# A change to a kernel

A Trainium2 kernel in raw Bass. Each change is traced through the code before it is run; then its result is given, and at the end why.

## The inputs

From the reference program:

~~~python
kernel_name = 'mk_decoder_preln_d2_seqx_r8_5aea9e'
~~~

The reference program's inputs, by name, type and shape:

~~~text
x: float32 [4, 256, 512]
ctx_4096: float32 [4, 64, 512]
mask_1x1xSxS2_ff0: float32 [1, 1, 256, 64]
L0_attn_Wq: float32 [512, 4096]
L0_attn_bq: float32 [4096]
L0_attn_Wk: float32 [512, 4096]
L0_attn_bk: float32 [4096]
L0_attn_Wv: float32 [512, 4096]
L0_attn_bv: float32 [4096]
L0_attn_Wo: float32 [4096, 512]
L0_attn_bo: float32 [512]
L0_attn_gq: float32 [128]
L0_attn_gk: float32 [128]
L0_xattn_q_proj_w: float32 [4096, 512]
L0_xattn_k_proj_w: float32 [1024, 512]
L0_xattn_v_proj_w: float32 [1024, 512]
L0_xattn_o_proj_w: float32 [512, 4096]
L0_xattn_q_norm_w: float32 [128]
L0_xattn_k_norm_w: float32 [128]
L0_ffn_gate_w: float32 [512, 8]
L0_ffn_expert_w: float32 [8, 512, 512]
L1_attn_wq: float32 [512, 512]
L1_attn_bq: float32 [512]
L1_attn_wk: float32 [512, 512]
L1_attn_bk: float32 [512]
L1_attn_wv: float32 [512, 512]
L1_attn_bv: float32 [512]
L1_attn_wl: float32 [512, 512]
L1_attn_bl: float32 [512]
L1_xattn_Wq: float32 [1536, 512]
L1_xattn_Wk: float32 [384, 512]
L1_xattn_Wv: float32 [384, 512]
L1_xattn_Wo: float32 [512, 1536]
L1_ffn_W_base: float32 [512, 512]
L1_ffn_b_base: float32 [512]
L1_ffn_W_gate: float32 [8, 512]
L1_ffn_A: float32 [8, 16, 512]
L1_ffn_B: float32 [8, 512, 16]
~~~

## The kernel

This version passes the check below. Parts that the changes do not touch are left out, as marked.

~~~python
from contextlib import ExitStack
import concourse.bass as bass
from concourse import mybir
F32 = mybir.dt.float32
F32R = mybir.dt.float32r
U32 = mybir.dt.uint32
ALU = mybir.AluOpType
ACT = mybir.ActivationFunctionType
AX = mybir.AxisListType
ds = bass.ds
P = 128
B, SEQ, D = 4, 256, 512
T = B * SEQ
TC = T // P
KC = D // P
CTX = 64
LN_EPS = 1e-5
QC = SEQ // P
HG = 4
RING = 2
class Core:
    def __init__(self, nc, ctx):
# ... lines 23 to 41 left out
        self.proj = [bank(f"proj{i}") for i in range(RING)]
# ... lines 43 to 53 left out
class Norm:
    def __init__(self, core, bias=None, bias_loaded=None, pair=None, column=lambda i: i * P):
# ... lines 56 to 66 left out
    def vector(self, dve, after=lambda i: None):
# ... lines 68 to 72 left out
        def add_bias(i):
# ... lines 74 to 76 left out
            dve.tensor_tensor(c.x[:, i, :], c.x[:, i, :], self.bias, ALU.add)
# ... lines 78 to 92 left out
    def gpsimd(self, pool):
        c, n0 = self.c, self.n0
        for i in range(TC):
            pool.wait_ge(self.mean_ready, n0 + i + 1)
            pool.tensor_scalar(c.shift[:, i:i + 1], c.mv[:, i, 0:1], -1.0, None, ALU.mult)
            pool.tensor_scalar(c.vareps[:, i:i + 1], c.mv[:, i, 1:2], LN_EPS, None, ALU.add)\
# ... lines 99 to 105 left out
    def tensor(self, pe, after=lambda i: None):
# ... lines 107 to 116 left out
    def scalar(self, act, after=lambda i: None):
        c, n0 = self.c, self.n0
        hT, ready = (self.pair.hi, self.hi_ready) if self.pair else (c.hT, self.hT_ready)
        for i in range(TC + 1):
# ... lines 121 to 126 left out
            if i >= 1:
                act.wait_ge(self.turned, n0 + i)
                act.copy(hT[:, :, self.columns(i - 1)],
                         c.turn[(i - 1) % 2][:].rearrange("p (k t) -> p k t", k=KC)).then_inc(ready, 1)
                after(i - 1)
def self_attention(nc, core, io, name, eps):
    HPG = 2
    GROUPS = 32 // HPG
    W = HPG * P
# ... lines 136 to 140 left out
    PROJ = []
# ... lines 142 to 144 left out
    TURNS = []
    for c in range(TC):
        TURNS += [("qk", c - 2)] * (c >= 2)
        TURNS += [("probs", s - 2) for s in (2 * c, 2 * c + 1) if s >= 2]
    TURNS += [("probs", UNITS - 2), ("probs", UNITS - 1), ("qk", TC - 2), ("qk", TC - 1)]
    with ExitStack() as ctx:
        sb = lambda n, shape: ctx.enter_context(nc.sbuf_tensor(f"{name}_{n}", shape, F32))
        sem = lambda n: core.hold.enter_context(nc.semaphore(f"{name}_{n}"))
# ... lines 153 to 161 left out
        tok = sb("tok", [P, 3, 2 * W])
# ... lines 163 to 171 left out
        core.h = probs[:].rearrange("p (a b) k -> p a (b k)", a=2)
# ... lines 173 to 190 left out
        proj_free = sem("proj_free")
# ... lines 192 to 197 left out
        turn_free = sem("turn_free")
# ... lines 199 to 210 left out
        proj_base = lambda k: 2 * TC + k * 3 * TC if not isinstance(k, int) or k >= 0 else 0
        def proj_use(k, what, project, attend):
            order = [u for u in PROJ if (u[0] == "out" and attend) or (u[0] != "out" and project)]
            n = order.index(what)
            return proj_base(k) + n, core.proj[n % 2]
        def turn_use(k, what, project, attend):
            order = [t for t in TURNS if (t[0] == "qk" and project) or (t[0] == "probs" and attend)]
            n = order.index(what)
            base = TC + k * len(TURNS) if not isinstance(k, int) or k >= 0 else 0
# ... lines 220 to 228 left out
        with nc.Block() as block:
            @block.sync
            def _(sp):
# ... lines 232 to 250 left out
                def loads(k, par, more_w, more_bias):
                    if more_bias:
                        sp.wait_ge(proj_free, proj_base(k) + RING)
# ... lines 254 to 269 left out
            def _(pool):
# ... lines 271 to 277 left out
                def iteration(k, par, project, attend, split):
                    for c in range(TC):
                        if project:
                            n = (k + 1) * TC + c
                            pool.wait_ge(ss_ready, n + 1)
                            pool.tensor_tensor(ms[:, c % 2, :], ss[:, c % 2, :], epsilon[:], ALU.add)\
# ... lines 284 to 296 left out
            def _(dve):
                dve.wait_ge(x_loaded, 32)
                dve.sem_inc(proj_free, RING)
                dve.sem_inc(outp_free, RING)
# ... lines 301 to 310 left out
                def normalise(k, c):
                    dve.wait_ge(rms_ready, (k + 1) * TC + c + 1)
                    t = tok[:, c % 3, :].rearrange("p (h d) -> p h d", d=P)
                    dve.tensor_tensor(t, t, rms[:, c % 2, :].unsqueeze(2).broadcast_to([P, 2 * HPG, P]),
                                      ALU.mult).then_inc(qk_normed, 1)
                def divide(k, s):
                    dve.wait_ge(score_free, k * UNITS + s + 1 + RING)
                    dve.reciprocal(rsum[:, s % 4:s % 4 + 1], sums[:, s % 4:s % 4 + 1]).then_inc(rsum_ready, 1)
                    dve.wait_ge(rsum_ready, k * UNITS + s + 1)
                    dve.tensor_scalar(probs[:, s % 4, :], probs[:, s % 4, :], rsum[:, s % 4:s % 4 + 1], None,
                                      ALU.mult).then_inc(probs_ready, 1)
                def out_lo(k, u):
                    b, h, _ = unit(2 * u)
                    dve.wait_ge(out_hi_ready, k * OUTS + u + 1)
                    at = slice(b * SEQ, (b + 1) * SEQ)
                    dve.tensor_tensor(outT.lo[:, h, at], core.outp[u % 2][:, 0:SEQ],
# ... lines 327 to 332 stand in the diff
                            if c == 0:
                                dve.wait_ge(bias_loaded[1 - par], 48 * bias_round(k, par))
                            n, bank = proj_use(k, ("qk", c), project, attend)
                            dve.wait_ge(proj_ready, n + 1)
                            dve.tensor_tensor(tok[:, c % 3, :], bank[:, :], bias[:, 1 - par, 0:2 * W],
                                              ALU.add).then_inc(proj_free, 1)
                            n, bank = proj_use(k, ("v", c), project, attend)
                            dve.wait_ge(proj_ready, n + 1)
                            dve.tensor_tensor(v[:, 1 - par, c, :], bank[:, 0:W],
                                              bias[:, 1 - par, 2 * W:3 * W], ALU.add).then_inc(proj_free, 1)
                            dve.wait_ge(sq_ready, (k + 1) * TC + c + 1)
                            dve.tensor_reduce(ss[:, c % 2, :], sq[:].rearrange("p (h d) -> p h d", d=P),
                                              AX.X, ALU.add).then_inc(ss_ready, 1)
                            if c >= 1:
# ... lines 347 to 353 stand in the diff
                                                  AX.X, ALU.max, negate=True).then_inc(max_ready, 1)
                                if s >= 5 and s % 2 == 1:
                                    out_lo(k, (s - 5) // 2)
                    if attend:
                        divide(k, UNITS - 1)
# ... lines 359 to 367 left out
                def add_out(k, i, project):
                    n, bank = proj_use(k, ("out", i), project, True)
                    dve.wait_ge(proj_ready, n + 1)
                    dve.tensor_tensor(core.x[:, i, :], bank[:, :], core.x[:, i, :], ALU.add).then_inc(proj_free, 1)
                def bias_round(k, par):
                    if isinstance(k, int):
# ... lines 374 to 377 left out
            def _(act):
                act.sem_inc(turn_free, RING)
                act.sem_inc(score_free, RING)
                def split_w(g, par, piece):
                    if piece == 0:
                        act.wait_ge(raw_loaded, (g + 1) * 48)
                    act.copy(w.hi[:, par, piece, :], raw[:, piece, :]).then_inc(w_hi_ready, 1)
                def qk_out(k, c, par, project, attend):
# ... lines 386 to 390 left out
                    act.copy(kT[:, 1 - par, :, at], kk).then_inc(turn_free, 1)
                def probs_out(k, s, project, attend):
# ... lines 393 to 395 left out
                    act.copy(probsT[:, s // QC % 2, :, qc * P:(qc + 1) * P],
                             core.turn[bank][:, 0:SEQ].rearrange("p (k t) -> p k t", t=P)).then_inc(turn_free, 1)
                def out_hi(k, u):
                    b, h, _ = unit(2 * u)
                    act.wait_ge(outp_ready, k * OUTS + u + 1)
                    act.copy(outT.hi[:, h, b * SEQ:(b + 1) * SEQ], core.outp[u % 2][:, 0:SEQ])\
                        .then_inc(out_hi_ready, 1)
                def iteration(k, par, project, attend, split):
                    for c in range(TC):
                        if project:
                            n, _ = proj_use(k, ("qk", c), project, attend)
                            act.wait_ge(proj_free, n + 1 + RING)
                            if not (isinstance(k, int) and k < 0 and c == 0):
                                act.wait_ge(ss_ready, (k + 1) * TC + c)
                            act.activation(sq[:], tok[:, c % 3, :], ACT.Square,
                                           scale=float(P) ** -0.5).then_inc(sq_ready, 1)
                            if c >= 2:
                                qk_out(k, c - 2, par, project, attend)
                        if attend:
# ... lines 415 to 426 stand in the diff
                            act.wait_ge(raw_o_loaded, (k + 1) * 16)
                            act.copy(wo.hi[:], raw_o[:]).then_inc(wo_hi_ready, 1)
                    if attend:
                        probs_out(k, UNITS - 2, project, attend)
                        out_hi(k, OUTS - 2)
                        probs_out(k, UNITS - 1, project, attend)
                        out_hi(k, OUTS - 1)
# ... lines 434 to 440 left out
            def _(pe):
                def project_chunk(k, c, par, project, attend):
                    at = slice(c * P, (c + 1) * P)
                    for what, cols in (("qk", slice(0, 2 * W)), ("v", slice(2 * W, 3 * W))):
                        n, bank = proj_use(k, (what, c), project, attend)
                        pe.wait_ge(proj_free, n + 1)
# ... lines 447 to 452 left out
                def qk_turn(k, c, project, attend):
                    n, bank = turn_use(k, ("qk", c), project, attend)
                    pe.wait_ge(qk_normed, (k + 1) * TC + c + 1)
                    pe.wait_ge(turn_free, n + 1)
                    for h in range(2 * HPG):
                        last = pe.transpose(core.turn[bank][:, h * P:(h + 1) * P],
                                            tok[:, c % 3, h * P:(h + 1) * P], core.ident[:])
# ... lines 460 to 466 left out
                def probs_turn(k, s, project, attend):
                    n, bank = turn_use(k, ("probs", s), project, attend)
                    pe.wait_ge(probs_ready, k * UNITS + s + 1)
                    pe.wait_ge(turn_free, n + 1)
# ... lines 471 to 474 left out
                def weigh(k, u, par, project, attend):
                    b, h, _ = unit(2 * u)
                    n, _ = turn_use(k, ("probs", 2 * u + 1), project, attend)
                    pe.wait_ge(turn_free, n + 1 + RING)
# ... lines 479 to 483 left out
                def output(k, i, project):
# ... lines 485 to 489 left out
                    pe.wait_ge(proj_free, n + 1)
# ... lines 491 to 495 left out
                def iteration(k, par, project, attend, split):
                    if project:
                        pe.wait_ge(w_ready, (k + 2) * PIECES)
                    for c in range(TC):
# ... lines 500 to 503 left out
                        if attend:
                            if c == 0:
                                pe.wait_ge(turn_free, turn_base(k) + RING)
                                pe.wait_ge(proj_free, proj_base(k) + RING)
# ... lines 508 to 528 left out
                def turn_base(k):
                    return TC + k * len(TURNS)
# ... lines 531 to 533 left out
def context_attention(nc, core, io, name, eps):
    GROUPS = 8
    W = HG * P
    KCH = B * CTX // P
    ITEMS = KCH + TC
    ROWS = B * QC
    PIECES = KC
    FIRST_W = range(2, 2 + PIECES)
    SCORES = {2 * h: h for h in range(HG)}
    PROBS = {2 * h + 2: h for h in range(HG)}
    WEIGH = {2 * h + 3: h for h in range(HG)}
    TURNS = []
    for c in range(ITEMS):
        TURNS += [("item", c - 2)] * (c >= 2)
        TURNS += [("probs", PROBS[c])] if c in PROBS else []
    TURNS += [("item", ITEMS - 2), ("item", ITEMS - 1)]
    with ExitStack() as ctx:
        sb = lambda n, shape: ctx.enter_context(nc.sbuf_tensor(f"{name}_{n}", shape, F32))
        sem = lambda n: core.hold.enter_context(nc.semaphore(f"{name}_{n}"))
# ... lines 553 to 562 left out
        tok = sb("tok", [P, 3, W])
# ... lines 564 to 571 left out
        logits = sb("logits", [P, ROWS * CTX])
        exps = sb("exps", [P, 2, ROWS * CTX])
        core.h = exps
# ... lines 575 to 586 left out
        wo_loaded = sem("wo_loaded")
        w_hi_ready = sem("w_hi_ready")
        w_ready = sem("w_ready")
        wo_hi_ready = sem("wo_hi_ready")
        wo_ready = sem("wo_ready")
        proj_ready = sem("proj_ready")
        proj_free = sem("proj_free")
        sq_ready = sem("sq_ready")
        ss_ready = sem("ss_ready")
        ms_ready = sem("ms_ready")
        rms_ready = sem("rms_ready")
        normed = sem("normed")
        turn_ready = sem("turn_ready")
        turn_free = sem("turn_free")
# ... lines 601 to 603 left out
        shifted_ready = sem("shifted_ready")
        exps_ready = sem("exps_ready")
# ... lines 606 to 615 left out
        proj_base = lambda k: ITEMS + k * (ITEMS + TC) if not isinstance(k, int) or k >= 0 else 0
        out_use = lambda k, i, project: proj_base(k) + (ITEMS if project else 0) + i
        def turn_use(k, what, project, attend):
            order = [t for t in TURNS if (t[0] == "item" and project) or (t[0] == "probs" and attend)]
            n = order.index(what)
            base = ITEMS + k * len(TURNS) if not isinstance(k, int) or k >= 0 else 0
# ... lines 622 to 629 left out
        with nc.Block() as block:
# ... lines 631 to 658 left out
            def _(pool):
# ... lines 660 to 667 left out
                def iteration(k, par, project, attend, split):
                    for c in range(ITEMS):
                        if project:
                            n, hs = (k + 1) * ITEMS + c, heads(c)
                            pool.wait_ge(ss_ready, n + 1)
                            pool.tensor_tensor(ms[:, c % 2, 0:hs], ss[:, c % 2, 0:hs], epsilon[:, 0:hs], ALU.add)\
                                .then_inc(ms_ready, 1)
                            pool.wait_ge(ms_ready, n + 1)
                            pool.tensor_tensor(rms[:, c % 2, 0:hs], ms[:, c % 2, 0:hs], core.neg_half[:, 0:hs],
# ... lines 677 to 680 left out
                                               ALU.subtract).then_inc(wo_ready, 1)
                    if split:
                        split_w(k + 2, range(PIECES if attend else PIECES // 2))
                all_iterations(pool, iteration)
            @block.vector
            def _(dve):
                rows = lambda a: a.rearrange("p (r k) -> p r k", k=CTX)
                each = lambda a: a.unsqueeze(2).broadcast_to([P, ROWS, CTX])
                def lower_w(g, piece):
                    dve.wait_ge(w_hi_ready, g * PIECES + piece + 1)
                    dve.tensor_tensor(w.lo[:, piece, :], raw[:, piece, :], w.hi[:, piece, :].bitcast(F32),
                                      ALU.subtract).then_inc(w_ready, 1)
# ... lines 693 to 704 left out
                def normalise(k, c):
                    hs = heads(c)
                    dve.wait_ge(rms_ready, (k + 1) * ITEMS + c + 1)
                    t = tok[:, c % 3, 0:hs * P].rearrange("p (h d) -> p h d", d=P)
                    dve.tensor_tensor(t, t, rms[:, c % 2, 0:hs].unsqueeze(2).broadcast_to([P, hs, P]),
                                      ALU.mult).then_inc(normed, 1)
                def shift(k, h):
                    s = h % 2
                    dve.wait_ge(score_ready, k * HG + h + 1)
                    dve.tensor_tensor(logits[:], core.score[s][:, :],
                                      mask[:].rearrange("p a q b k -> p (a q b k)"), ALU.add).then_inc(score_free, 1)
                    dve.wait_ge(score_free, k * HG + h + 1 + RING)
                    dve.tensor_reduce(top[:, s, :], rows(logits[:]), AX.X, ALU.max).then_inc(max_ready, 1)
                    dve.wait_ge(max_ready, k * HG + h + 1)
                    dve.tensor_tensor(rows(logits[:]), rows(logits[:]), each(top[:, s, :]),
                                      ALU.subtract).then_inc(shifted_ready, 1)
                def divide(k, h):
                    s = h % 2
                    dve.wait_ge(exps_ready, k * HG + h + 1)
                    dve.tensor_reduce(total[:, s, :], rows(exps[:, s, :]), AX.X, ALU.add).then_inc(total_ready, 1)
                    dve.wait_ge(total_ready, k * HG + h + 1)
                    dve.reciprocal(total[:, s, :], total[:, s, :]).then_inc(rsum_ready, 1)
                    dve.wait_ge(rsum_ready, k * HG + h + 1)
                    dve.tensor_tensor(rows(exps[:, s, :]), rows(exps[:, s, :]), each(total[:, s, :]),
                                      ALU.mult).then_inc(probs_ready, 1)
# ... lines 730 to 736 left out
                def iteration(k, par, project, attend, split):
                    for c in range(ITEMS):
                        if project:
                            hs = heads(c)
                            dve.wait_ge(sq_ready, (k + 1) * ITEMS + c + 1)
                            dve.tensor_reduce(ss[:, c % 2, 0:hs], sq[:, 0:hs * P].rearrange("p (h d) -> p h d", d=P),
                                              AX.X, ALU.add).then_inc(ss_ready, 1)
                            if c >= 1:
                                normalise(k, c - 1)
                        if attend:
                            if c in SCORES:
                                shift(k, SCORES[c])
                            if c - 1 in SCORES:
                                divide(k, SCORES[c - 1])
                            if c in WEIGH:
                                out_lo(k, WEIGH[c])
                    if project:
                        normalise(k, ITEMS - 1)
                    if not attend:
                        for piece in range(PIECES // 2, PIECES):
                            lower_w(1, piece)
                    if attend:
                        for i in range(TC):
                            dve.wait_ge(proj_ready, out_use(k, i, project) + 1)
                            dve.tensor_tensor(core.x[:, i, :], core.proj[i % 2][:, :], core.x[:, i, :],
                                              ALU.add).then_inc(proj_free, 1)
                all_iterations(dve, iteration)
            @block.scalar
            def _(act):
                act.sem_inc(turn_free, RING)
                act.sem_inc(score_free, RING)
                act.sem_inc(proj_free, RING)
                act.sem_inc(outp_free, 1)
                def split_w(g, pieces=range(PIECES)):
                    if pieces[0] == 0:
                        act.wait_ge(w_loaded, (g + 1) * 48)
                    for piece in pieces:
                        act.copy(w.hi[:, piece, :], raw[:, piece, :]).then_inc(w_hi_ready, 1)
                def item_out(k, c, par):
                    act.wait_ge(proj_ready, proj_base(k) + c + 1)
                    hs = heads(c)
                    if c < KCH:
                        act.copy(v[:, 1 - par, c, :], core.proj[c % 2][:, P:2 * P])
                    act.copy(tok[:, c % 3, 0:hs * P], core.proj[c % 2][:, 0:hs * P]).then_inc(proj_free, 1)
                    act.wait_ge(proj_free, proj_base(k) + c + 1 + RING)
                    if not (isinstance(k, int) and k < 0 and c == 0):
                        act.wait_ge(ss_ready, (k + 1) * ITEMS + c)
                    act.activation(sq[:, 0:hs * P], tok[:, c % 3, 0:hs * P], ACT.Square,
                                   scale=float(P) ** -0.5).then_inc(sq_ready, 1)
                def turn_out(k, c, par, project, attend):
                    n, bank = turn_use(k, ("item", c), project, attend)
                    act.wait_ge(turn_ready, n + 1)
                    if c < KCH:
                        ins = act.copy(kT[:, 1 - par, c * P:(c + 1) * P], core.turn[bank][:, 0:P])
# ... lines 791 to 794 left out
                    ins.then_inc(turn_free, 1)
                def iteration(k, par, project, attend, split):
                    for c in range(ITEMS):
# ... lines 798 to 801 left out
                        if attend and c < HG:
                            if c == 0:
                                act.wait_ge(proj_ready, proj_base(k))
# ... lines 805 to 820 stand in the diff
                                hi = outT.hi[:, h, :].rearrange("p (a b t) -> p a b t", a=B // 2, b=2)
                                for b in range(2):
                                    last = act.copy(hi[:, :, b, :], core.outp[b][:, :].rearrange("p (a t) -> p a t", t=SEQ))
                                last.then_inc(out_hi_ready, 1)
                    if project:
                        for c in (ITEMS - 2, ITEMS - 1):
# ... lines 827 to 829 left out
                def first_split(i):
                    if i == FIRST_W[0] - 1:
                        act.wait_ge(ctx_loaded, 16)
                        act.copy(ctxT.hi[:], raw_ctx).then_inc(ctx_hi_ready, 1)
                    if i in FIRST_W:
                        split_w(0, [FIRST_W.index(i)])
                norm.scalar(act, first_split)
                act.wait_ge(gain_ready, 1)
                all_iterations(act, iteration)
            @block.tensor
            def _(pe):
                def project_item(k, c):
                    pe.wait_ge(proj_free, proj_base(k) + c + 1)
                    src, i, cols = (ctxT, c, slice(W, W + 2 * P)) if c < KCH else (hT, c - KCH, slice(0, W))
                    at = slice(i * P, (i + 1) * P)
                    for j in range(KC):
                        last = product(pe, core.proj[c % 2][:, 0:cols.stop - cols.start], src.hi[:, j, at],
                                       src.lo[:, j, at], w.hi[:, j, cols], w.lo[:, j, cols],
                                       start=(j == 0), stop=(j == KC - 1))
                    last.then_inc(proj_ready, 1)
                def turn_item(k, c, project, attend):
                    n, bank = turn_use(k, ("item", c), project, attend)
                    pe.wait_ge(normed, (k + 1) * ITEMS + c + 1)
                    pe.wait_ge(turn_free, n + 1)
                    for h in range(heads(c)):
                        last = pe.transpose(core.turn[bank][:, h * P:(h + 1) * P],
                                            tok[:, c % 3, h * P:(h + 1) * P], core.ident[:])
                    last.then_inc(turn_ready, 1)
# ... lines 858 to 866 left out
                def turn_probs(k, h, project, attend):
                    n, bank = turn_use(k, ("probs", h), project, attend)
                    pe.wait_ge(probs_ready, k * HG + h + 1)
                    pe.wait_ge(turn_free, n + 1)
                    for a in range(B // 2 * QC):
                        last = pe.transpose(core.turn[bank][:, a * P:(a + 1) * P],
                                            exps[:, h % 2, a * P:(a + 1) * P], core.ident[:])
                    last.then_inc(turn_ready, 1)
                def weigh(k, h, par, project, attend):
                    n, _ = turn_use(k, ("probs", h), project, attend)
                    pe.wait_ge(turn_free, n + 1 + RING)
# ... lines 878 to 881 left out
                                         v[rows, par, b // 2, :], turned[rows, b // 2, :],
                                         start=True, stop=True)
                    last.then_inc(outp_ready, 1)
                def output(k, i, project):
                    if i == 0:
                        pe.wait_ge(wo_ready, (k + 1) * HG)
                    pe.wait_ge(proj_free, out_use(k, i, project) + 1)
                    at = slice(i * P, (i + 1) * P)
                    for h in range(HG):
                        if i == 0:
                            pe.wait_ge(outp_free, k * HG + h + 2)
                        last = product(pe, core.proj[i % 2][:, :], outT.hi[:, h, at], outT.lo[:, h, at],
# ... lines 894 to 902 stand in the diff
                        if project:
                            project_item(k, c)
# ... lines 905 to 921 stand in the diff
                            output(k, i, project)
                norm.tensor(pe)
                pe.wait_ge(norm.hT_ready, norm.hT_done)
                pe.wait_ge(ctx_ready, 1)
                all_iterations(pe, iteration)
def latent_attention(nc, core, io, name):
# ... lines 928 to 930 left out
    W = HG * DH
# ... lines 932 to 939 left out
    PROJ = [("q", *Q_STEPS[c]) for c in sorted(Q_STEPS)] + TAIL + [("out", i) for i in range(TC)]
    FIRST = [("v", i) for i in range(TC)] + [("vc", b) for b in range(B)] + [("k", b) for b in range(B)] \
        + [("q", h, i) for h in range(HG) for i in range(HALVES)]
    with ExitStack() as ctx:
        sb = lambda n, shape: ctx.enter_context(nc.sbuf_tensor(f"{name}_{n}", shape, F32))
        sem = lambda n: core.hold.enter_context(nc.semaphore(f"{name}_{n}"))
# ... lines 946 to 958 left out
        core.h = probs[:].rearrange("p a k -> p (a k)")[:, 0:2 * D].rearrange("p (a d) -> p a d", a=2)
# ... lines 960 to 975 left out
        proj_free = sem("proj_free")
        vg_ready = sem("vg_ready")
        turn_ready = sem("turn_ready")
        turn_free = sem("turn_free")
# ... lines 980 to 994 left out
        first = lambda k: isinstance(k, int) and k < 0
        proj_base = lambda k: 0 if first(k) else len(FIRST) + k * len(PROJ)
# ... lines 997 to 1001 left out
        def proj_use(k, what, project):
            n = order_of(k, project).index(what)
            return proj_base(k) + n, core.proj[n % 2]
# ... lines 1005 to 1016 left out
        with nc.Block() as block:
# ... lines 1018 to 1063 left out
            def _(dve):
                dve.sem_inc(proj_free, RING)
                dve.sem_inc(outp_free, RING)
# ... lines 1067 to 1076 left out
                def copy_values(what):
# ... lines 1078 to 1080 left out
                    dve.tensor_copy(out, bank[0:P if what[0] == "v" else CTX, 0:W]).then_inc(proj_free, 1)
                def proj_lo(k, what):
# ... lines 1083 to 1091 left out
                    ins.then_inc(proj_free, 1)
                def divide(k, s):
                    dve.wait_ge(score_free, k * UNITS + s + 1 + RING)
                    dve.reciprocal(rsum[:, s % 4:s % 4 + 1], sums[:, s % 4:s % 4 + 1]).then_inc(rsum_ready, 1)
                    dve.wait_ge(rsum_ready, k * UNITS + s + 1)
                    dve.tensor_scalar(probs[:, s % 4, :], probs[:, s % 4, :], rsum[:, s % 4:s % 4 + 1], None,
                                      ALU.mult).then_inc(probs_ready, 1)
# ... lines 1099 to 1104 left out
                def iteration(k, project, attend, split):
# ... lines 1106 to 1114 left out
                    for c in range(STEPS):
                        if project and c in Q_STEPS:
                            proj_lo(k, ("q", *Q_STEPS[c]))
                        for s in range(c * PER_STEP, (c + 1) * PER_STEP):
# ... lines 1119 to 1121 left out
                            if s >= 1:
                                divide(k, s - 1)
                            if s >= 5 and s % 2 == 1:
                                out_lo(k, (s - 5) // 2)
                    divide(k, UNITS - 1)
# ... lines 1127 to 1135 left out
                    for i in range(TC):
                        n, bank = proj_use(k, ("out", i), project)
                        dve.wait_ge(proj_ready, n + 1)
                        dve.tensor_tensor(core.x[:, i, :], bank[:, :], core.x[:, i, :], ALU.add)\
                            .then_inc(proj_free, 1)
                all_iterations(dve, iteration)
            @block.scalar
            def _(act):
                act.sem_inc(turn_free, RING)
                act.sem_inc(score_free, RING)
                def proj_hi(k, what):
# ... lines 1147 to 1149 left out
                    if what[0] == "k":
                        ins = act.copy(hi, src)
# ... lines 1152 to 1154 left out
                def split_w(loads, cols):
                    act.wait_ge(w_loaded, 16 + loads * 32)
                    act.copy(w.hi[:, :, cols], raw[:, :, cols]).then_inc(w_hi_ready, 1)
                def probs_out(k, s):
                    act.wait_ge(turn_ready, k * UNITS + s + 1)
                    qc, u, bank = s % QC, s // QC, core.turn[s % 2]
                    act.copy(probsT[:, u % 2, 0:2, qc * P:(qc + 1) * P],
                             bank[:, 0:2 * P].rearrange("p (k t) -> p k t", t=P))
                    act.copy(probsT[0:CTX, u % 2, 2, qc * P:(qc + 1) * P], bank[0:CTX, 2 * P:3 * P])\
                        .then_inc(turn_free, 1)
                def out_hi(k, u):
                    h, b, _ = unit(2 * u)
                    act.wait_ge(outp_ready, k * OUTS + u + 1)
                    act.copy(outT.hi[:, h, b * SEQ:(b + 1) * SEQ], core.outp[u % 2][0:DH, 0:SEQ])\
                        .then_inc(out_hi_ready, 1)
                def iteration(k, project, attend, split):
# ... lines 1171 to 1176 left out
                    else:
                        for c in range(STEPS):
                            if project and c in Q_STEPS:
                                proj_hi(k, ("q", *Q_STEPS[c]))
                            if c in WO_STEPS:
                                h = WO_STEPS[c]
                                if h == 0:
                                    act.wait_ge(proj_ready, proj_base(k))
                                if h % 2 == 0:
                                    act.wait_ge(wo_loaded, (k * 2 + h // 2 + 1) * 16)
                                act.copy(wo.hi[:, h, :], raw_o[0:DH, h % 2, :]).then_inc(wo_hi_ready, 1)
                            for s in range(c * PER_STEP, (c + 1) * PER_STEP):
# ... lines 1189 to 1191 left out
                                act.activation(probs[:, s % 4, :], core.score[s % 2][:, 0:KEYS], ACT.Exp,
                                               bias=nmax[:, s % 4:s % 4 + 1],
                                               accum_out=sums[:, s % 4:s % 4 + 1]).then_inc(score_free, 1)
                                if s >= 5 and s % 2 == 1:
                                    out_hi(k, (s - 5) // 2)
# ... lines 1197 to 1200 left out
                        out_hi(k, OUTS - 2)
# ... lines 1202 to 1204 left out
                        out_hi(k, OUTS - 1)
# ... lines 1206 to 1210 left out
                def first_split(i):
                    if i == 2:
                        split_w(0, slice(0, W))
                    if i == 4:
                        act.wait_ge(ctx_loaded, 16)
                        act.copy(context(hT.hi[:]), by_batch(raw_ctx)).then_inc(ctx_hi_ready, 1)
# ... lines 1217 to 1219 left out
            def _(pe):
                def project(k, what):
                    n, bank = proj_use(k, what, True)
                    pe.wait_ge(proj_free, n + 1)
# ... lines 1224 to 1248 left out
                def probs_turn(k, s):
                    pe.wait_ge(probs_ready, k * UNITS + s + 1)
                    pe.wait_ge(turn_free, k * UNITS + s + 1)
# ... lines 1252 to 1255 left out
                def weigh(k, u):
# ... lines 1257 to 1259 left out
                    pe.wait_ge(turn_free, k * UNITS + 2 * u + 2 + RING)
# ... lines 1261 to 1266 left out
                def output(k, i, project):
# ... lines 1268 to 1271 left out
                    pe.wait_ge(proj_free, n + 1)
# ... lines 1273 to 1277 left out
                def iteration(k, project_next, attend, split):
                    if not attend:
# ... lines 1280 to 1287 left out
                        pe.wait_ge(proj_free, len(FIRST) + RING)
                        return
                    pe.wait_ge(proj_free, proj_base(k) - TC + RING)
# ... lines 1291 to 1320 left out
class Router:
    def __init__(self, core, ctx, name, probabilities, logits):
# ... lines 1323 to 1325 left out
        self.source = logits
        sb = lambda n, shape, dt=F32: ctx.enter_context(nc.sbuf_tensor(f"{name}_{n}", shape, dt))
        sem = lambda n: core.hold.enter_context(nc.semaphore(f"{name}_{n}"))
        self.gate = sb("gate", [P, KC, E])
        self.ids = sb("ids", [P, E])
        self.logits = sb("logits", [P, TC, E])
# ... lines 1332 to 1353 left out
    def scalar(self, act):
        act.wait_ge(self.exp_in_ready, 1)
        if self.probabilities:
            act.activation(self.logits[:], self.shifted[:], ACT.Exp).then_inc(self.exp_ready, 1)
        else:
            act.activation(self.share[:, :, 1], self.row[:], ACT.Exp).then_inc(self.exp_ready, 1)
    def vector(self, dve):
# ... lines 1361 to 1366 left out
        link(dve.tensor_copy(self.logits[:], self.source[:, 0:TC * E].rearrange("p (c e) -> p c e", e=E)))
# ... lines 1368 to 1401 left out
def expert_mixture(nc, core, io, name):
# ... lines 1403 to 1406 left out
    with ExitStack() as ctx:
        sb = lambda n, shape: ctx.enter_context(nc.sbuf_tensor(f"{name}_{n}", shape, F32))
        sem = lambda n: core.hold.enter_context(nc.semaphore(f"{name}_{n}"))
        core.h = sb("h", [P, 2, D])
# ... lines 1411 to 1422 left out
        out_free = sem("out_free")
# ... lines 1424 to 1426 left out
        FIRST = [i for i in range(TC) if i != TC - 2] + [TC - 2]
        with nc.Block() as block:
# ... lines 1429 to 1456 left out
            def _(dve):
# ... lines 1458 to 1464 left out
                def add(e, i):
                    dve.wait_ge(out_ready, e * TC + (FIRST.index(i) if isinstance(e, int) else i) + 1)
                    dve.scalar_tensor_tensor(core.x[:, i, :], banks[i][:, :], route.weight[:, i, ds(e, 1)],
                                             core.x[:, i, :], ALU.mult, ALU.add).then_inc(out_free, 1)
# ... lines 1469 to 1474 left out
            def _(act):
                def split(e, par):
                    act.wait_ge(raw_loaded[par], (e - par) * 8 + 16 if not isinstance(e, int) else e // 2 * 16 + 16)
                    if not isinstance(e, int) or e >= 2:
                        act.wait_ge(out_ready, (e - 1) * TC)
                    act.copy(w[par].hi[:], raw[:, par, :, :]).then_inc(w_hi_ready, 1)
                def first_split(i):
                    if i == 1:
                        split(0, 0)
                    if i == 2:
                        act.wait_ge(route.loaded, 32)
                        act.copy(gate.hi[:], route.gate[:]).then_inc(gate_ready, 1)
                norm.scalar(act, first_split)
                split(1, 1)
                for i in range(HALVES):
                    act.wait_ge(logitsT_ready, i + 1)
                    act.copy(logitsT[:, i * D:(i + 1) * D], banks[LOGITS[i]][0:E, :]).then_inc(logitsT_copied, 1)
# ... lines 1492 to 1496 left out
            def _(pe):
# ... lines 1498 to 1526 left out
                def experts(e, par):
                    pe.wait_ge(w_ready, e + 1)
                    for i in range(TC):
                        pe.wait_ge(out_free, (e - 1) * TC + i + 1)
# ... lines 1531 to 1535 left out
def adapted_linear(nc, core, io, name, out):
    R = 16
    SCALING = 16.0 / R
    with ExitStack() as ctx:
        core.hT = ctx.enter_context(nc.sbuf_tensor(f"{name}_hT", [P, KC, T], F32))
        core.h = ctx.enter_context(nc.sbuf_tensor(f"{name}_h", [P, 2, D], F32))
        sb = lambda n, shape: ctx.enter_context(nc.sbuf_tensor(f"{name}_{n}", shape, F32))
        sem = lambda n: core.hold.enter_context(nc.semaphore(f"{name}_{n}"))
# ... lines 1544 to 1561 left out
        with nc.Block() as block:
# ... lines 1563 to 1578 left out
            def _(dve):
                norm.vector(dve)
                route.vector(dve)
                for i in range(TC + 1):
# ... lines 1583 to 1588 left out
                    if i >= 1:
                        dve.wait_ge(out_ready, i)
                        dve.tensor_tensor(core.x[:, i - 1, :], core.proj[(i - 1) % 2][:, :], core.x[:, i - 1, :],
                                          ALU.add).then_inc(x_ready, 1)
            @block.scalar
            def _(act):
                norm.scalar(act)
                route.scalar(act)
                for i in range(TC):
                    act.wait_ge(turned, i + 1)
                    act.copy(lowT[:, i % 2, :], core.turn[i % 2][:, 0:P]).then_inc(lowT_ready, 1)
# ... lines 1600 to 1632 left out
def head_attention(nc, core, io, name):
# ... lines 1634 to 1636 left out
    ROWS = DH + PACK
# ... lines 1638 to 1647 left out
    with ExitStack() as ctx:
        sb = lambda n, shape: ctx.enter_context(nc.sbuf_tensor(f"{name}_{n}", shape, F32))
        sem = lambda n: core.hold.enter_context(nc.semaphore(f"{name}_{n}"))
# ... lines 1651 to 1666 left out
        core.h = probs[:, 0:RING, :]
# ... lines 1668 to 1677 left out
        proj_free = sem("proj_free")
# ... lines 1679 to 1685 left out
        shifted_ready = sem("shifted_ready")
# ... lines 1687 to 1708 left out
        with nc.Block() as block:
            @block.sync
            def _(sp):
# ... lines 1712 to 1728 left out
                for j in range(3):
                    for c in range(KC):
                        sp.wait_ge(proj_free, (j * KC + c + 1) * HALVES + RING)
# ... lines 1732 to 1764 left out
            def _(dve):
                dve.sem_inc(proj_free, RING)
# ... lines 1767 to 1773 left out
                for j in range(3):
                    scale = float(DH) ** -0.5 if j == 0 else 1.0
                    for c in range(KC):
                        if j >= 1:
                            dve.wait_ge(to_dram[c], 16 * j)
                        for i in range(HALVES):
                            n = (j * KC + c) * HALVES + i
                            dve.wait_ge(proj_ready, n + 1)
                            dve.tensor_scalar(stage[:, c, i * D:(i + 1) * D], core.proj[n % 2][:, :],
                                              bias[:, j, c:c + 1], scale, ALU.add, ALU.mult)\
                                .then_inc(proj_free, 1)
# ... lines 1785 to 1791 left out
                def softmax(i, j, peeled):
# ... lines 1793 to 1799 left out
                    dve.tensor_tensor(packs(shifted[:, j % DEEP, :]), packs(core.score[ur][:, :]),
                                      nmax[:, ur, :].unsqueeze(2).broadcast_to([P, PACKS, P]), ALU.subtract)\
                        .then_inc(shifted_ready, 1)
# ... lines 1803 to 1817 left out
            def _(act):
                def split_w(j, c):
# ... lines 1820 to 1824 left out
                    act.copy(w.hi[:, :, at], raw[:, :, at]).then_inc(w_hi_ready, 1)
# ... lines 1826 to 1830 left out
                def turn_out(u, ur):
                    act.wait_ge(probs_turned, u + 1)
                    act.copy(probsT[:, ur, :], core.outp[ur][:, :]).then_inc(probsT_ready, 1)
                def softmax(i, j, peeled):
# ... lines 1835 to 1844 left out
                    act.wait_ge(shifted_ready, u + 1)
                    act.activation(probs[:, j % DEEP, :], shifted[:, j % DEEP, :], ACT.Exp).then_inc(probs_ready, 1)
# ... lines 1847 to 1850 left out
            def _(pe):
                norm.tensor(pe)
                pe.wait_ge(norm.hT_ready, norm.hT_done)
                for j in range(3):
                    for c in range(KC):
                        pe.wait_ge(w_ready, j * KC + c + 1)
                        for i in range(HALVES):
                            n = (j * KC + c) * HALVES + i
                            pe.wait_ge(proj_free, n + 1)
# ... lines 1860 to 1884 left out
                def scores(i, j, peeled):
# ... lines 1886 to 1895 left out
                    if not (peeled and j < RING):
                        pe.wait_ge(shifted_ready, u - 1)
# ... lines 1898 to 1911 left out
                pe.wait_ge(proj_free, 3 * KC * HALVES + RING)
# ... lines 1913 to 1928 left out
        core = Core(nc, ctx)
# ... lines 1930 to 1978 left out
~~~

## The check

Each version is built for the chip and then run in the instruction-level simulator with its race detector on. The run must end, and the outputs must be finite and agree with the reference within bounds. A version can fail by a data race, a semaphore race, a deadlock, NaN or inf, wrong values, a read of memory that it has not written, or a refusal by the build. The simulator fills memory that was never written with NaN and refuses most reads of bytes that still belong to an earlier tile.

## Change 1, to the kernel above

~~~diff
--- before.py
+++ after.py
@@ -327,6 +327,8 @@
                                       outT.hi[:, h, at].bitcast(F32), ALU.subtract).then_inc(outp_free, 1)
                 def iteration(k, par, project, attend, split):
                     for c in range(TC):
+                        if attend and c:
+                            divide(k, 2 * c - 1)
                         if attend and c - 1 in OUT_STEPS:
                             add_out(k, OUT_STEPS[c - 1], project)
                         if project:
@@ -347,7 +349,7 @@
                                 normalise(k, c - 1)
                         if attend:
                             for s in (2 * c, 2 * c + 1):
-                                if s >= 1:
+                                if s % 2:
                                     divide(k, s - 1)
                                 dve.wait_ge(score_ready, k * UNITS + s + 1)
                                 dve.tensor_reduce(nmax[:, s % 4:s % 4 + 1], core.score[s % 2][:, 0:SEQ],
@@ -415,12 +417,12 @@
                             for s in (2 * c, 2 * c + 1):
                                 if s >= 2:
                                     probs_out(k, s - 2, project, attend)
+                                if s >= 5 and s % 2 == 1:
+                                    out_hi(k, (s - 5) // 2)
                                 act.wait_ge(max_ready, k * UNITS + s + 1)
                                 act.activation(probs[:, s % 4, :], core.score[s % 2][:, 0:SEQ], ACT.Exp,
                                                bias=nmax[:, s % 4:s % 4 + 1],
                                                accum_out=sums[:, s % 4:s % 4 + 1]).then_inc(score_free, 1)
-                                if s >= 5 and s % 2 == 1:
-                                    out_hi(k, (s - 5) // 2)
                         if split and c < PIECES:
                             split_w(k + 2, par, c)
                         if attend and c == 1:
@@ -805,16 +807,16 @@
                                 act.wait_ge(wo_loaded, (k + 1) * 16)
                             act.copy(wo.hi[:, c, :], raw_o[:, c, :]).then_inc(wo_hi_ready, 1)
                         if attend:
-                            if c in SCORES:
-                                h = SCORES[c]
-                                act.wait_ge(shifted_ready, k * HG + h + 1)
-                                act.activation(exps[:, h % 2, :], logits[:], ACT.Exp).then_inc(exps_ready, 1)
                             if c in PROBS:
                                 h = PROBS[c]
                                 n, bank = turn_use(k, ("probs", h), project, attend)
                                 act.wait_ge(turn_ready, n + 1)
                                 act.copy(turned[:].rearrange("p a q -> p (a q)"), core.turn[bank][:, :])\
                                     .then_inc(turn_free, 1)
+                            if c in SCORES:
+                                h = SCORES[c]
+                                act.wait_ge(shifted_ready, k * HG + h + 1)
+                                act.activation(exps[:, h % 2, :], logits[:], ACT.Exp).then_inc(exps_ready, 1)
                             if c in WEIGH:
                                 h = WEIGH[c]
                                 act.wait_ge(outp_ready, k * HG + h + 1)
@@ -894,9 +896,6 @@
                                        wo.hi[:, h, :], wo.lo[:, h, :], start=(h == 0), stop=(h == HG - 1))
                     last.then_inc(proj_ready, 1)
                 def iteration(k, par, project, attend, split):
-                    if attend:
-                        pe.wait_ge(turn_free, ITEMS + k * len(TURNS) + RING)
-                        pe.wait_ge(proj_free, proj_base(k) + RING)
                     if project:
                         pe.wait_ge(w_ready, (k + 2) * PIECES)
                     for c in range(ITEMS):
@@ -905,17 +904,19 @@
                             if c >= 2:
                                 turn_item(k, c - 2, project, attend)
                         if attend:
+                            if c == 0:
+                                pe.wait_ge(turn_free, ITEMS + k * len(TURNS) + RING)
+                                pe.wait_ge(proj_free, proj_base(k) + RING)
+                            if c in PROBS:
+                                turn_probs(k, PROBS[c], project, attend)
                             if c in SCORES:
                                 scores(k, SCORES[c], par)
-                            if c in PROBS:
-                                turn_probs(k, PROBS[c], project, attend)
                             if c in WEIGH:
                                 weigh(k, WEIGH[c], par, project, attend)
-                    if project:
-                        turn_item(k, ITEMS - 2, project, attend)
                     if attend:
                         output(k, 0, project)
                     if project:
+                        turn_item(k, ITEMS - 2, project, attend)
                         turn_item(k, ITEMS - 1, project, attend)
                     if attend:
                         for i in range(1, TC):
~~~

### Trace

1. Hunks, in order.
- H1 (self_attention, DVE): adds `divide(k, 2 * c - 1)` at the top of trip c ≥ 1; touches `rsum`, `sums`, `probs`, `score_free`, `rsum_ready`, `probs_ready`.
- H2 (DVE): the in-loop `divide(k, s - 1)` runs only for odd s.
- H3 (ACT): `out_hi` moves ahead of the Exp; `outp`, `outT.hi`, `outp_ready`, `out_hi_ready`.
- H4 (context_attention, ACT): the copy into `turned` moves ahead of the Exp from `logits` into `exps`; `turn_ready`, `turn_free`, `shifted_ready`, `exps_ready`.
- H5/H6 (PE): the `turn_free` and `proj_free` waits move behind `project_item(k, 0)`; `turn_probs` goes before `scores`; `turn_item(k, ITEMS - 2)` goes after `output(k, 0)`.

2. H1/H2, counts. UNITS = 16. c=0: divide 0. c=1: divide 1 on top, then 2. c=7: 13, then 14. Tail: 15. Each appears once, ascending, so `k * UNITS + s + 1` still holds. divide(2c−1) waits `score_free` ≥ 16k+2c+2, Exp(2c−1), which needs max(2c−1) from DVE trip c−1 and earlier PE turns fed by divide(2c−3) or lower. No cycle. Slot (2c−1)%4 stays guarded by `probs_ready`.

3. H3. out_hi(u) at s = 2u+5 needs weigh(u), which waits for the copy probs_out(2u+1), issued on ACT at s = 2u+3. The PE position of `weigh` is left out. DVE `out_lo(u)` follows max(s), which needs only scores(s) from PE; the printed lines show no cycle.

4. H4, constants. KCH = 2, ITEMS = 10, SCORES {0:0, 2:1, 4:2, 6:3}, PROBS {2:0, 4:1, 6:2, 8:3}, WEIGH {3:0, 5:1, 7:2, 9:3}. ACT at c=2h+2: copy of turned(h), then Exp(h+1). PE at c=2h+2: turn_probs(h), then scores(h+1). turn_probs(h) needs `probs_ready` from divide(h) at DVE c=2h+1, which needs Exp(h) at ACT c=2h. All point backwards; no deadlock.

5. `logits` is a single buffer: `sb("logits", [P, ROWS * CTX])`. shift(k, h+1) overwrites it with `dve.tensor_tensor(logits[:], core.score[s]...` at DVE c=2h+2. Does Exp(h) finish reading first? divide(k, h) at c=2h+1 has `dve.wait_ge(exps_ready, k * HG + h + 1)` ahead of it on DVE. Closed.

6. `exps` slot h%2: Exp(h+2) writes it at ACT c=2h+4; turn_probs(h) reads it on PE at c=2h+2. ACT waited `turn_ready` ≥ n+1 for probs(h) at c=2h+2. Closed. `turned`: the copy for h+1 waits on turn_probs(h+1), which follows weigh(h) on PE, and the Trainium skill, "PSUM — Partial Sum Buffer", states matmuls complete in program order. Ordered.

7. `core.score[s]`: scores(h+1) now follows turn_probs(h); its own waits are left out.

8. H5, moved `proj_free` wait. Who increments `proj_free`? ACT in `item_out` and DVE in the output adds. Does `project_item(k, 0)` collide? It waits `proj_free` ≥ base+1. With k=0: base = 10, initial 2, so 11 means items 0..8 of k=−1 copied; bank 0 last held item 8. For k=1: base = 28, 29 means 27 uses freed, through out 6 (bank 0). Bank safe.

9. Can two engines' increments interleave? After `project_item(k, 0)`, ACT increments for item 0 once `proj_ready` ≥ base+1. DVE's increment for out 7 of k−1 needs only `proj_ready` ≥ base. Previously PE waited `proj_free` ≥ base+2 before projecting item 0, so out 7's increment came first. Now nothing printed puts it first. For k=1: value 29, then two increments outstanding, DVE(out 7) and ACT(item 0). `pe.wait_ge(proj_free, proj_base(k) + RING)` = 30 is met by either. So is `project_item(1, 1)`'s wait, base+2 = 30, which guards bank 1 that DVE reads for out 7.

10. Does ACT order itself after DVE's add 7 before the item 0 copy? `item_out` waits only `proj_ready` before `.then_inc(proj_free, 1)`; `act.wait_ge(proj_free, base + c + 1 + RING)` = 31 comes after it. ACT's earlier tail includes `turn_out` of items 8, 9, needing `normed`, which DVE issues before its add loop. The call of `item_out` is in lines 798–801, left out. PE's `pe.wait_ge(w_ready, ...)` comes from Pool or the k=−1 `lower_w`, not from the adds. self_attention has the wait at c == 0 too, but there DVE makes every printed `proj_free` increment. Here the wait at 30 is ambiguous.

11. `turn_free` wait: c=0 has no turn before it; same effect, ACT the only incrementer.

12. H6 tail. turn_item(8) after output(0): `turn_ready` order is unchanged (probs 3, item 8, item 9). output(0) needs `outp_free` and `proj_free` ≥ base+11 (ACT item 8 copy), neither dependent on turn_item(8). Output increments by DVE start after normalise(9), hence after ACT's item 9 copy. Sound.

13. Weighing. k=0 is clean, since k=−1 has no outputs. From k=1 with `project`, the wait for 30 can be met by ACT's or DVE's unordered increment; that holds structurally on every schedule. The bank 1 write against DVE's read follows from it and comes later. Forecast: a semaphore race on `proj_free` in context_attention.

Verdict before the run: it fails with a semaphore race (chance of passing: 17 in 100).

### Result

The version failed with a semaphore race.

~~~text
SemaphoreRace: Activation (I-6050) increments semaphore 153:context_proj_free from 30 to 31 and is not ordered after PE (I-7156)'s wait for it >= 30, which can be met by DVE (I-5335) (incremented it to 30) and also by this update: on hardware the wait may pass after either.
~~~

## Trying a fix

Steps 9, 10 and 13: k=1 gives base 28, so PE's wait is for 30. The message's increment to 30 is DVE's for out 7, and 30 to 31 is ACT's for item 0. The count must be awaited before `project_item(k, 0)` lets ACT proceed.

~~~diff
--- before.py
+++ after.py
@@ -899,4 +899,6 @@
                     if project:
                         pe.wait_ge(w_ready, (k + 2) * PIECES)
+                    if attend:
+                        pe.wait_ge(proj_free, proj_base(k) + RING)
                     for c in range(ITEMS):
                         if project:
@@ -907,5 +909,4 @@
                             if c == 0:
                                 pe.wait_ge(turn_free, ITEMS + k * len(TURNS) + RING)
-                                pe.wait_ge(proj_free, proj_base(k) + RING)
                             if c in PROBS:
                                 turn_probs(k, PROBS[c], project, attend)
~~~

ACT's item 0 increment now needs a matmul that PE issues after its wait for 30, so it cannot meet that wait, and the repeated wait in `project_item(k, 1)` is safe too. The awaited adds need only outputs already issued, so no cycle appears. The `turn_free` wait stays moved, since only ACT increments it. At the tail, DVE's adds follow ACT's item 9 through `normalise`. The remaining risk is another fault in left-out lines. Chance of passing: 88 in 100.

The patched version passed the check.

The pass confirms that one count wait before `project_item(k, 0)` is enough here; the patched version was not run on a chip. It cures the fault and gives up one overlap: item 0's projection again waits for the previous round's last add. The `turn_free` wait stays late, though no run tested that alone. The cause's "must be awaited" is too strong: ACT could also await that count itself before its item 0 increment.

## Why change 1 failed

The rule comes from the message: where a wait needs only one more increment, it may not be open to either of two that nothing orders. In the passing kernel `pe.wait_ge(proj_free, proj_base(k) + RING)` stood before `project_item(k, 0)`, so ACT's next increment came after it.

A chip can be harmed (not run): if ACT increments first, PE writes `core.proj[1]` while DVE may still read out 7 there, which the Trainium skill, "PSUM — Partial Sum Buffer", describes as a collision giving wrong data.

The trace in hindsight. Step 9 decided it, with the right cause. The list in step 12, "(probs 3, item 8, item 9)", leaves out item 7, which comes after probs 3; the order is unchanged, as the step says. Step 10 left open whether the unprinted call of `item_out` orders ACT after DVE's last add; the message shows that nothing there does. Steps 2, 3, 7 and 10 rested partly on left-out lines. The bank 1 write of steps 9 and 13 is closed in the patched version too: PE waits for all eight adds before it projects item 0, and so before item 1.

To carry over. When a wait is moved later on a semaphore that two engines increment, list the increments still outstanding at the new position and check that each one either is needed to reach the waited value or is ordered after the wait or after the increments that the wait counts. An early wait for the full count may be the only line that keeps the two engines' increments in order.
